# A change to a kernel

A Trainium2 kernel in raw Bass. Each change is traced through the code before it is run; then its result is given, and at the end why.

## The inputs

From the reference program:

~~~python
kernel_name = 'mk_decoder_preln_d1_seqx_r8_06d996'
~~~

The reference program's inputs, by name, type and shape:

~~~text
x: float32 [4, 256, 256]
ctx_1024: float32 [4, 256, 128]
L0_attn_Wq: float32 [256, 256]
L0_attn_Wk: float32 [256, 256]
L0_attn_Wv: float32 [256, 256]
L0_attn_Wo: float32 [256, 256]
L0_xattn_Wq: float32 [128, 128]
L0_xattn_bq: float32 [128]
L0_xattn_Wk: float32 [128, 128]
L0_xattn_bk: float32 [128]
L0_ffn_router_w: float32 [256, 64]
L0_ffn_router_bias: float32 [64]
L0_ffn_wg: float32 [64, 256, 64]
L0_ffn_wu: float32 [64, 256, 64]
L0_ffn_wd: float32 [64, 64, 256]
L0_ffn_swg: float32 [2, 256, 256]
L0_ffn_swu: float32 [2, 256, 256]
L0_ffn_swd: float32 [2, 256, 256]
~~~

## The kernel

This version passes the check below. Parts that the changes do not touch are left out, as marked.

~~~python
from contextlib import ExitStack
import concourse.bass as bass
from concourse import mybir
P = 128
ALU = mybir.AluOpType
ACT = mybir.ActivationFunctionType
F32 = mybir.dt.float32
BF16 = mybir.dt.bfloat16
I32 = mybir.dt.int32
U32 = mybir.dt.uint32
AX = mybir.AxisListType
HEADS = 16
EPS = 1e-5
TOP = 4
MASKED = -1e30
PARTS = 6
MISC_BANKS = 4
GROUP = 8
Y_SLOTS = 4
PT_SLOTS = 8
ROW_SLOTS = TOP
SKIPPED = 8192
def head(k, h):
    stages = [("probs", k, h)]
    if h % 2 == 1:
        stages.append(("causal", k, h // 2))
    if h % 4 == 1 and h > 4:
        stages.append(("pv", k, h // 4 - 1))
    return stages
def stage_order(batches):
    last = batches - 1
    order = [("ln1_stats", 0), ("ln1_apply", 0), ("x_turn", 0), ("qk", 0, 0), ("stack_parts", 0, 0), ("qk", 0, 1), ("stack_parts", 0, 1),
             ("x_weights",)]
# ... lines 34 to 44 left out
        after = {0: [("o_turn", k - 2)], 2: [("wo", k - 2), ("ln2_stats", k - 2)], 5: [("ln2_apply", k - 2)], 6: [("ln2_turn", k - 2)],
                 8: [("xattn", k - 2), ("ln3_stats", k - 2)], 11: [("ln3_apply", k - 2)], 12: [("ln3_turn", k - 2)],
                 14: [("router", k - 2)], 15: [("router_exp", k - 2)]}
# ... lines 48 to 55 left out
        if k >= 1:
            order.append(("pv", k - 1, HEADS // 4 - 1))
    a, b = last - 1, last
    order += [("m_turn", b), ("o_back", a, 0), ("o_back", a, 1), ("ctx_turn", b), ("o_turn", a), ("hot", a - 1), ("ctx_qk", b)]
    after = {0: [("choose", a - 1)], 1: [("wo", a), ("ln2_stats", a)], 3: [("energy", b)], 5: [("energy_exp", b)], 6: [("ln2_apply", a)], 7: [("ln2_turn", a)],
             8: [("att_scale", b)], 10: [("xattn", a), ("ln3_stats", a)], 12: [("att_turn", b)], 15: [("ln3_apply", a)]}
    for h in range(HEADS):
        order += head(b, h) + after.get(h, [])
    order += [("pv", b, HEADS // 4 - 1), ("ln3_turn", a), ("o_back", b, 0), ("o_back", b, 1), ("router", a), ("o_turn", b), ("router_exp", a),
              ("wo", b), ("ln2_stats", b), ("hot", a), ("sh_up", 0), ("ln2_apply", b), ("choose", a), ("ln2_turn", b), ("xattn", b),
              ("ln3_stats", b), ("sh_up", 1), ("ln3_apply", b), ("ln3_turn", b), ("router", b), ("router_exp", b), ("hot", b), ("sh_up", 2),
              ("choose", b),
              ("rank",), ("starts",), ("tiles",), ("positions",)]
    order += [("rows", 0), ("sh_up", 3), ("rows", 1)] + [("sh_down", T) for T in range(4)] + [("rows", 2)]
    for j in range(4):
        order += [("sh_up", 4 + j), ("rows", 3 + j)]
    order += [("rows", 7)] + [("sh_down", T) for T in range(4, 8)]
    return order
IN_MISC = ("x_weights", "x_turn", "qk", "v", "m_turn", "ctx_turn", "ctx_qk", "stack", "energy", "att_turn",
           "o_back", "o_turn", "wo", "ln2_turn", "xattn", "ln3_turn", "router", "pv", "sh_down", "rank", "starts", "tiles")
def decoder_layer(nc, x, ctx, wq, wk, wv, wo, xwq, xbq, xwk, xbk, rw, rb, wg, wu, wd, swg, swu, swd, out):
    B, S, D = x.shape
    C = ctx.shape[2]
    E, _, F = wg.shape
    SH, _, HS = swg.shape
    DK = D // HEADS
    N = B * S
    NT = N // P
    TB = S // P
    DC = D // P
    HC = SH * HS // P
    PAIRS = N * TOP
    MAX_TILES = -(-(PAIRS // P + E) // GROUP) * GROUP
    MIN_LAST = (PAIRS // P - 1) // GROUP
    MAX_LAST = MAX_TILES // GROUP - 1
    ROW = D + 2
    SCALE = float(DK) ** -0.5
    assert TB == 2 and DC == 2 and C == P and HEADS * DK == D and F * 2 == P and D == 2 * P and HC == 4
    ORDER = stage_order(B)
    NORM = {s[0][:3] + str(s[1]): i for i, s in enumerate([s for s in ORDER if s[0].endswith("_stats")])}
    MISC = {s: i for i, s in enumerate([s for s in ORDER if s[0] in IN_MISC])}
    with ExitStack() as stack:
        def sb(name, shape, dt=F32):
            return stack.enter_context(nc.sbuf_tensor("sb_" + name, shape, dt))
        def sem(name):
            return stack.enter_context(nc.semaphore(name))
        def bank(name):
            return stack.enter_context(nc.psum_tensor("ps_" + name, [P, 512], F32))
        score_banks = [bank("s0"), bank("s1")]
        prob_banks = [bank("p0"), bank("p1")]
        misc = [bank(f"m{i}") for i in range(MISC_BANKS)]
        rows_dram = nc.dram_tensor("rows_scratch", (PAIRS + P, ROW), F32, kind="Internal").ap()
        y_dram = nc.dram_tensor("y_scratch", (PAIRS, D), F32, kind="Internal").ap()
        shared_region = sb("attention_or_down", [P, E * D])
        at = [0]
        def part(words):
            at[0] += words
            return shared_region[:, at[0] - words:at[0]]
# ... lines 114 to 132 left out
        chosen = sb("chosen", [P, NT, TOP, E], BF16)
        o_t = sb("o_t", [P, 4, S])
        tok = sb("tok", [P, TB, D])
        feat = sb("feat", [P, DC, S])
# ... lines 137 to 157 left out
        ones_b = sb("ones_b", [P, P], BF16)
        ones = sb("ones", [P, P])
        before = sb("before", [E, E])
# ... lines 161 to 183 left out
        top_f = sb("top_f", [P, TB, 8])
        r_max = sb("r_max", [P, 2])
        r_sum = sb("r_sum", [P, 2])
        top_s = sb("top_s", [P, TB, TOP])
        top_sum = sb("top_sum", [P, 2])
        chose = sb("chose", [P, NT, E], BF16)
        cnt = sb("cnt", [E, 8])
        cnt_i = sb("cnt_i", [E, 1], I32)
        cnt_q = sb("cnt_q", [P, 1], I32)
        wide = o_flat[0:E, 0:3 * P].rearrange("p (r c) -> p r c", r=3)
        in_tile = o_flat[0:E, 384:384 + 2 * MAX_TILES].rearrange("p (r c) -> p r c", r=2)
        tile_f = o_flat[:, 640:640 + 2 * MAX_TILES].rearrange("p (r c) -> p r c", r=2)
        rank_sb = feat[:, :, :].rearrange("p c t -> p (c t)").rearrange("p (t e) -> p t e", t=NT)
        penalty = sb("penalty", [P, MAX_TILES])
        tile_i = sb("tile_i", [P, 2 * MAX_TILES + 1], I32)
        pos_i = sb("pos_i", [P, NT * TOP], I32)
        prod = tok[:, :, :].rearrange("p t (k e) -> p t k e", k=TOP)
        exp_hot = wq_flat[:, 1024:1536].rearrange("p (t k e) -> p t k e", t=TB, k=TOP)
        pos_f = sb("pos_f", [P, NT * TOP])
        row_in = early[:, 0:GROUP * ROW].rearrange("p (s r) -> p s r", s=GROUP)
        y_out = o_flat[:, 0:Y_SLOTS * D].rearrange("p (s n) -> p s n", s=Y_SLOTS)
        xt_in = wq_flat[:, 0:2 * D].rearrange("p (s c t) -> p s c t", s=2, c=DC)
        sil_in = wq_flat[:, 512:640].rearrange("p (s f) -> p s f", s=2)
        h_in = wq_flat[:, 640:768].rearrange("p (s f) -> p s f", s=2)
        ht_in = wq_flat[0:F, 768:1024].rearrange("p (s t) -> p s t", s=2)
# ... lines 209 to 215 left out
        ctx_in = sem("ctx_in")
        misc_full = [sem(f"misc_full{i}") for i in range(MISC_BANKS)]
        misc_free = [sem(f"misc_free{i}") for i in range(MISC_BANKS)]
        (consts, ident_ok, var_ok, rstd_ok, ln1_ok, tok_ok, feat_ok, xt_ok, part1_ok, rest_ok, part2_ok, stk_ok, stk3_ok, stk_used,
         v_ok, stack_ok_d, stack_ok_a, m_part_ok, mt_ok, m_rows, dve, pool, act) = map(sem, (
             "consts", "ident_ok", "var_ok", "rstd_ok", "ln1_ok", "tok_ok", "feat_ok", "xt_ok", "part1_ok", "rest_ok", "part2_ok",
             "stk_ok", "stk3_ok", "stk_used", "v_ok", "stack_ok_d", "stack_ok_a", "m_part_ok", "mt_ok", "m_rows",
             "dve", "pool", "act"))
        (scores_full, scores_used, probs_full, probs_used, causal_ok, pv_done, ot_ok, ctxt_ok, ctxqk_ok, emax_ok, esum_ok, att_ok,
         attt_ok, res_ok, flatt_ok, logits_ok, expd_ok, chose_ok, info_ok) = map(sem, (
             "scores_full", "scores_used", "probs_full", "probs_used", "causal_ok", "pv_done", "ot_ok", "ctxt_ok", "ctxqk_ok",
             "emax_ok", "esum_ok", "att_ok", "attt_ok", "res_ok", "flatt_ok", "logits_ok", "expd_ok", "chose_ok", "info_ok"))
        (up_full, sil_ok, hid_ok, down_done, count_ok, span_ok, tiles_ok, pos_ok, iota_ok, xwt_ok) = map(sem, (
            "up_full", "sil_ok", "hid_ok", "down_done", "count_ok", "span_ok", "tiles_ok", "pos_ok", "iota_ok", "xwt_ok"))
        erec_ok, hot_ok, exp_hot_ok = map(sem, ("erec_ok", "hot_ok", "exp_hot_ok"))
        rows_filled = sem("rows_filled")
        row_sent = [sem(f"row_sent{i}") for i in range(ROW_SLOTS)]
        row_here = [sem(f"row_here{i}") for i in range(GROUP)]
        y_sent = [sem(f"y_sent{i}") for i in range(Y_SLOTS)]
        (turned, xt_here, gu_done, sil_here, h_here, h_turned, ht_here, y_done, y_here, pair_here) = map(sem, (
            "turned", "xt_here", "gu_done", "sil_here", "h_here", "h_turned", "ht_here", "y_done", "y_here", "pair_here"))
        y_loaded = [sem(f"y_loaded{T}") for T in range(NT)]
        sum_ok, stored = sem("sum_ok"), sem("stored")
        def misc_take(eng, s):
            i = MISC[s]
            if i >= MISC_BANKS:
                eng.wait_ge(misc_free[i % MISC_BANKS], i // MISC_BANKS)
            return misc[i % MISC_BANKS]
        def misc_wait(eng, s):
            i = MISC[s]
            eng.wait_ge(misc_full[i % MISC_BANKS], i // MISC_BANKS + 1)
            return misc[i % MISC_BANKS]
        def full(s):
            return misc_full[MISC[s] % MISC_BANKS]
        def free(s):
            return misc_free[MISC[s] % MISC_BANKS]
        def as_bf16(b):
            return b[:, :].bitcast(BF16)
        def key_blocks(blocks, h):
            v = blocks.rearrange("p (a c) -> p a c", a=3)
            return (v[:, 1::-1, :], v[:, 2, :]) if h % 2 == 0 else (v[:, 1:3, :], v[:, 0, :])
        block = stack.enter_context(nc.Block())
        NG = HEADS // 4
        @block.sync
        def _(sp):
# ... lines 261 to 268 left out
            sp.dma_start(x_bias[:, 1:2], xbk.rearrange("(p o) -> p o", o=1)).then_inc(xb_in, 16)
            sp.dma_start(w_o[:, :, :], wo.rearrange("(c p) n -> p c n", p=P)).then_inc(wo_in, 16)
            sp.dma_start(r_w[:, :, :], rw.rearrange("(c p) n -> p c n", p=P)).then_inc(r_in, 16)
            sp.dma_start(r_bias[:, :], rb.rearrange("(o e) -> o e", o=1).broadcast_to([P, E])).then_inc(r_in, 16)
# ... lines 273 to 277 left out
            def load_experts(n):
                nonlocal loads
                for e0, i, w in late[loads:loads + n]:
                    sp.dma_start(gate_up[:, e0:e0 + 8, i, :], w[e0:e0 + 8].rearrange("e (p c) f -> p e (c f)", p=P)).then_inc(gu_in, 16)
                loads += n
# ... lines 283 to 297 left out
            for i in range(ROW_SLOTS):
                sp.wait_ge(row_sent[i], 16 * NT * TOP // ROW_SLOTS)
            sp.wait_ge(tail_in, 16)
            sp.wait_ge(tiles_ok, 1)
            sp.wait_ge(down_done, NT)
            last = nc.sync.value_load(tile_i[0:1, 2 * MAX_TILES:2 * MAX_TILES + 1], min_val=MIN_LAST, max_val=MAX_LAST)
            groups = last + 1
            def load_rows(j, i):
                first = nc.sync.value_load(tile_i[0:1, bass.ds(i + MAX_TILES, 1)], min_val=0, max_val=PAIRS)
                if not isinstance(i, int):
                    sp.wait_ge(turned, i - GROUP + 1)
                    sp.wait_ge(pair_here, i - GROUP + 1)
                sp.dma_start(row_in[:, j, :], rows_dram[bass.ds(first, P), :]).then_inc(row_here[j], 16)
# ... lines 311 to 320 left out
            for T in range(NT):
                sp.wait_ge(sum_ok, T + 1)
                b, t = divmod(T, TB)
                sp.dma_start(out[b, t * P:(t + 1) * P, :], xres[:, T, :]).then_inc(stored, 16)
            sp.wait_ge(stored, 16 * NT)
        @block.tensor
        def _(pe):
            def turn(dst, src, idm, s, last):
                ins = pe.transpose(dst, src, idm)
                if last:
                    ins.then_inc(full(s), 1)
            def turn_feat(s, src):
                b = misc_take(pe, s)
                for c in range(DC):
                    for t in range(TB):
                        turn(b[:, (c * TB + t) * P:(c * TB + t + 1) * P], src[:, t, c * P:(c + 1) * P], ident[:, :], s,
                             c == DC - 1 and t == TB - 1)
            pe.wait_ge(ident_ok, 1)
            for s in ORDER:
# ... lines 340 to 348 left out
                elif stage == "qk":
# ... lines 350 to 354 left out
                    for c in range(DC):
                        ins = pe.matmul(b[:, :], x_t[:, c, t * P:(t + 1) * P], w_qkv[:, c, 0:2 * D], start=c == 0, stop=c == DC - 1)
                    ins.then_inc(full(s), 1)
                elif stage == "v":
                    b = misc_take(pe, s)
                    for t in range(TB):
                        for c in range(DC):
                            ins = pe.matmul(b[:, t * D:(t + 1) * D], x_t[:, c, t * P:(t + 1) * P], w_qkv[:, c, 2 * D:3 * D],
                                            start=c == 0, stop=c == DC - 1)
                    ins.then_inc(full(s), 1)
                elif stage == "stack":
                    k, t, xx, half = a
# ... lines 367 to 371 left out
                    for i in range(8):
                        ins = pe.transpose(b[0:PARTS * DK, i * P:(i + 1) * P],
                                           stk[t][:, xx, half * 8 + i, :, :].rearrange("p r d -> p (r d)"), ident_b[:, :])
                    ins.then_inc(full(s), 1)
                elif stage == "scores":
                    k, h = a
# ... lines 378 to 384 left out
                    R = PARTS * DK
                    pe.matmul(b[:, 0:2 * P], sq[0:R, 0, h, P:2 * P], sq[0:R, 1, h, :], start=True, stop=False, skip_group_check=True)
                    pe.matmul(b[:, 2 * P:3 * P], sq[0:R, 0, h, 0:P], sq[0:R, 1, h, 0:P], start=False, stop=False, skip_group_check=True)
                    pe.matmul(b[:, P:3 * P], ident_b[:, :], mask_b[:, :, :].rearrange("p a b -> p (a b)"),
                              start=False, stop=True, skip_group_check=True).then_inc(scores_full, 1)
                elif stage == "m_turn":
                    k, = a
# ... lines 392 to 395 left out
                elif stage == "probs":
# ... lines 397 to 403 left out
                    R = PARTS * DK + 3
                    first, second = key_blocks(b[:, 0:3 * P], h)
                    pe.matmul(first, sq[0:R, 1, h, 0:P], sq[0:R, 0, h, :], start=True, stop=True, skip_group_check=True)
                    pe.matmul(second, sq[0:R, 1, h, P:2 * P], sq[0:R, 0, h, P:2 * P], start=False, stop=True,
                              skip_group_check=True).then_inc(probs_full, 1)
                elif stage == "pv":
                    k, g = a
# ... lines 411 to 418 left out
                    for j in range(4):
                        h = 4 * g + j
                        ins = pe.matmul(b[32 * j:32 * j + 32, P:2 * P], v_ones[k % 2][:, 1, h, :], key_blocks(pt[:, h % PT_SLOTS, :], h)[1],
                                        start=False, stop=True, skip_group_check=True)
                    ins.then_inc(full(s), 1)
                elif stage == "o_back":
                    k, t = a
# ... lines 426 to 433 left out
                elif stage == "wo":
# ... lines 435 to 439 left out
                    for t in range(TB):
                        for c in range(DC):
                            ins = pe.matmul(b[:, t * D:(t + 1) * D], feat[:, c, t * P:(t + 1) * P], w_o[:, c, :], start=c == 0, stop=c == DC - 1)
                    ins.then_inc(full(s), 1)
                elif stage == "ln2_turn":
                    pe.wait_ge(tok_ok, 2 * a[0] + 2)
# ... lines 446 to 452 left out
                elif stage == "ctx_qk":
                    k, = a
                    pe.wait_ge(ctxt_ok, k + 1)
                    if k == 0:
                        pe.wait_ge(xwt_ok, 1)
                    b = misc_take(pe, s)
                    for i in range(2):
                        ins = pe.matmul(b[:, i * S:(i + 1) * S], x_wt[:, i, :], ctx_t, start=True, stop=True)
                    ins.then_inc(full(s), 1)
                elif stage == "energy":
                    k, = a
                    pe.wait_ge(ctxqk_ok, k + 1)
                    b = misc_take(pe, s)
                    for t in range(TB):
                        ins = pe.matmul(b[:, t * S:(t + 1) * S], ctx_qk[:, 0, t * P:(t + 1) * P], ctx_qk[:, 1, :], start=True, stop=True)
                    ins.then_inc(full(s), 1)
                elif stage == "att_turn":
                    pe.wait_ge(att_ok, a[0] + 1)
                    turn_feat(s, att)
                elif stage == "xattn":
# ... lines 473 to 476 left out
                    for t in range(TB):
                        for c in range(DC):
                            ins = pe.matmul(b[:, t * S:(t + 1) * S], feat[:, c, t * P:(t + 1) * P], att_t[:, k % 2, c, :],
                                            start=c == 0, stop=c == DC - 1)
                    ins.then_inc(full(s), 1)
                elif stage == "ln3_turn":
                    pe.wait_ge(ln1_ok, B + a[0] + 1)
                    turn_feat(s, flat[:, a[0] * TB:(a[0] + 1) * TB, :])
                elif stage == "router":
# ... lines 486 to 490 left out
                    for t in range(TB):
                        T = k * TB + t
                        for c in range(DC):
                            ins = pe.matmul(b[:, t * E:(t + 1) * E], flat_t[:, c, T * P:(T + 1) * P], r_w[:, c, :], start=c == 0, stop=c == DC - 1)
                    ins.then_inc(full(s), 1)
                elif stage == "sh_up":
                    i, = a
# ... lines 498 to 504 left out
                    if i >= 2:
                        pe.wait_ge(hid_ok, i - 1)
                    bg, bu = (score_banks, prob_banks)[i % 2]
                    for b, w in ((bg, sh_g), (bu, sh_u)):
                        for c in range(DC):
                            ins = pe.matmul(b[:, :], w[:, c, j * P:(j + 1) * P], flat_t[:, c, tokens * 512:(tokens + 1) * 512],
                                            start=c == 0, stop=c == DC - 1)
                    ins.then_inc(up_full, 1)
                elif stage == "sh_down":
                    T, = a
                    if T == 0:
                        pe.wait_ge(shd_in, 16 * SH)
                    pe.wait_ge(hid_ok, HC * (T // 4 + 1))
                    b = misc_take(pe, s)
                    for j in range(HC):
                        ins = pe.matmul(b[:, 0:D], hid[:, j, (T % 4) * P:(T % 4 + 1) * P], sh_d[:, j, :], start=j == 0, stop=j == HC - 1)
                    ins.then_inc(full(s), 1)
                elif stage == "rank":
                    pe.wait_ge(chose_ok, B)
                    b = misc_take(pe, s)
                    for T in range(NT):
                        pe.matmul(b[:, T * E:(T + 1) * E], before_b[:, :], chose[:, T, :], start=T == 0, stop=False, skip_group_check=True)
                        for T2 in range(T):
                            ins = pe.matmul(b[:, T * E:(T + 1) * E], ones_b[:, :], chose[:, T2, :], start=False, stop=T2 == NT - 2,
                                            skip_group_check=True)
                    ins.then_inc(full(s), 1)
                elif stage == "starts":
                    b = misc_take(pe, s)
                    for T in range(NT):
                        ins = pe.matmul(b[0:E, 0:1], chose[:, T, :], ones_b[:, 0:1], start=T == 0, stop=T == NT - 1)
                    ins.then_inc(count_ok, 1)
                    pe.wait_ge(span_ok, 1)
                    pe.matmul(b[0:E, 0:1], upto[:, :], cnt[:, 1:2], start=True, stop=True)
                    pe.matmul(b[0:E, 1:2], before[:, :], cnt[:, 0:1], start=True, stop=True)
                    pe.matmul(b[:, 64:64 + E], wide[:, 0, :], before[:, :], start=True, stop=True).then_inc(full(s), 1)
                elif stage == "tiles":
                    pe.wait_ge(span_ok, 2)
                    b = misc_take(pe, s)
                    M = MAX_TILES
                    pe.matmul(b[:, 0:M], ones[0:E, :], in_tile[:, 0, :], start=True, stop=True)
                    pe.matmul(b[:, M:2 * M], wide[:, 1, :], in_tile[:, 1, :], start=True, stop=True)
                    pe.matmul(b[:, 2 * M:3 * M], wide[:, 2, :], in_tile[:, 1, :], start=True, stop=True)
                    pe.matmul(b[:, 3 * M:3 * M + 1], ones[0:E, :], cnt[:, 1:2], start=True, stop=True).then_inc(full(s), 1)
            pe.wait_ge(tiles_ok, 1)
            for i in range(MISC_BANKS):
                pe.wait_ge(misc_free[i], len([u for u in MISC.values() if u % MISC_BANKS == i]))
            pe.wait_ge(hid_ok, 2 * HC)
            pe.wait_ge(gu_in, 16 * 2 * (E // 8))
            pe.wait_ge(dw_in, 16 * (E // 16))
# ... lines 554 to 557 left out
            def read_expert(j, i):
                nc.tensor.reg_load(expert[j], tile_i[0:1, bass.ds(i, 1)])
            def expert_of(j):
                return nc.tensor.snap(expert[j], min_val=0, max_val=E - 1)
            def turn_rows(q, j, i):
                pe.wait_ge(row_here[j], q * 16 + 16)
                rows = row_in[:, j, 0:D].rearrange("p (m c) -> p c m", c=DC)
                pe.transpose(xt_b[j % 2][:, 0:P], rows[:, 0, :], ident[:, :])
                pe.transpose(xt_b[j % 2][:, P:2 * P], rows[:, 1, :], ident[:, :]).then_inc(turned, 1)
            def gate_and_up(j, i):
                e = expert_of(j)
                pe.wait_ge(xt_here, i + 1)
                b = gu_b[j % 2]
                for c in range(DC):
                    ins = pe.matmul(b[:, 0:2 * F], xt_in[:, j % 2, c, :], gate_up[:, bass.ds(e, 1), :, c * F:(c + 1) * F],
                                    start=c == 0, stop=c == DC - 1)
                ins.then_inc(gu_done, 1)
            def turn_h(j, i):
                here = i + 1 if isinstance(i, int) else nc.tensor.to_reg(i + 1)
                pe.wait_ge(tiles_ok, 1)
                pe.wait_ge(h_here, here)
                pe.transpose(ht_b[j % 2][0:F, 0:P], h_in[:, j % 2, :], ident[:, :]).then_inc(h_turned, 1)
            def down(j, i):
                e = expert_of(j)
                pe.wait_ge(ht_here, i + 1)
                if not isinstance(i, int) or i >= 2:
                    pe.wait_ge(y_here, i - 1)
                pe.matmul(y_b[j % 2][:, 0:D], ht_in[:, j % 2, :], down_w[:, bass.ds(e, 1), :], start=True, stop=True).then_inc(y_done, 1)
            for j in range(GROUP):
                read_expert(j, j)
# ... lines 588 to 610 left out
        def _(eng):
            A = nc.scalar
            def load_context(b_):
                eng.dma_start(ctx_sb, ctx[b_].rearrange("(t p) c -> p t c", p=P)).then_inc(ctx_in, 16)
            load_context(0)
            for s in ORDER:
# ... lines 617 to 626 left out
                if stage == "x_weights":
                    b = misc_wait(eng, s)
                    A.copy(x_wt[:, :, :], b[:, 0:2 * C].rearrange("p (x c) -> p x c", x=2)).then_inc(xwt_ok, 1)
                    eng.wait_ge(xwt_ok, 1)
                    eng.sem_inc(free(s), 1)
                elif stage == "x_turn":
# ... lines 633 to 682 left out
                elif stage == "pv":
# ... lines 684 to 686 left out
                    if g == 0 and k >= 1:
                        misc_wait(eng, ("o_back", k - 1, 1))
                    A.copy(o_t[:, g, :], b[:, 0:S]).then_inc(ot_ok, 1)
                    eng.wait_ge(ot_ok, NG * k + g + 1)
                    eng.sem_inc(free(s), 1)
                elif stage in ("o_turn", "ln2_turn"):
# ... lines 693 to 695 left out
                    if n >= 2:
                        misc_wait(eng, ("wo", k) if stage == "ln2_turn" else ("xattn", k - 1))
                    A.copy(feat[:, :, :], b[:, :].rearrange("p (c t) -> p c t", c=DC)).then_inc(feat_ok, 1)
                    eng.wait_ge(feat_ok, n)
                    eng.sem_inc(free(s), 1)
# ... lines 701 to 739 left out
                elif stage == "att_turn":
                    k, = a
                    b = misc_wait(eng, s)
                    if k >= 2:
                        misc_wait(eng, ("xattn", k - 2))
                    A.copy(att_t[:, k % 2, :, :], b[:, :].rearrange("p (c m) -> p c m", c=DC)).then_inc(attt_ok, 1)
                    eng.wait_ge(attt_ok, k + 1)
# ... lines 747 to 761 left out
                elif stage == "sh_up":
# ... lines 763 to 766 left out
                    b = (score_banks, prob_banks)[i % 2][0]
                    A.activation(sil[:, i % 2, :], b[:, :], ACT.Silu).then_inc(sil_ok, 1)
                elif stage == "rows":
                    T, = a
                    if T == 0:
                        eng.wait_ge(info_ok, B)
                        misc_wait(eng, ("xattn", B - 1))
                    for slot in range(TOP):
                        if T >= 1:
                            eng.wait_ge(row_sent[slot], 16 * T)
                        A.copy(row_out[:, slot, 0:D], flat[:, T, :])
                        A.copy(row_out[:, slot, D:ROW], pair_info[:, T * TOP + slot, :]).then_inc(rows_filled, 1)
            eng.wait_ge(tiles_ok, 1)
            last = nc.scalar.value_load(tile_i[0:1, 2 * MAX_TILES:2 * MAX_TILES + 1], min_val=MIN_LAST, max_val=MAX_LAST)
            groups = last + 1
            gu_b, y_b = prob_banks, misc[2:4]
            SENT = 16 * GROUP // Y_SLOTS
            def silu(j, i):
                eng.wait_ge(gu_done, i + 1)
                if not isinstance(i, int) or i >= 2:
                    eng.wait_ge(h_here, i - 1)
                A.activation(sil_in[:, j % 2, :], gu_b[j % 2][:, 0:F], ACT.Silu).then_inc(sil_here, 1)
            def weigh(q, j, i):
                eng.wait_ge(y_done, i + 1)
                if not isinstance(i, int) or i >= Y_SLOTS:
                    eng.wait_ge(y_sent[j % Y_SLOTS], q * SENT + j // Y_SLOTS * 16)
                A.activation(y_out[:, j % Y_SLOTS, :], y_b[j % 2][:, 0:D], ACT.Copy, scale=pair_w[:, j:j + 1]).then_inc(y_here, 1)
# ... lines 794 to 810 left out
        def _(eng):
            V = nc.vector
            steps = [0]
            def then(ins):
                steps[0] += 1
                ins.then_inc(dve, 1)
                eng.wait_ge(dve, steps[0])
            def stats(kind, k):
                for t in range(TB):
                    ins = V.bn_stats(bn[:, kind, t, :], xres[:, k * TB + t, :])
                then(ins)
                for t in range(TB):
                    ins = V.bn_aggr(mv[:, kind, t, :], bn[:, kind, t, :])
                then(ins)
                V.tensor_scalar(shift[:, kind, :], mv[:, kind, :, 0], -1.0, None, ALU.mult)
                V.tensor_scalar(mv[:, kind, :, 1], mv[:, kind, :, 1], EPS, None, ALU.add).then_inc(var_ok, 1)
            for s in ORDER:
                stage, a = s[0], s[1:]
# ... lines 829 to 851 left out
                    def three(v):
                        return v.unsqueeze(2).to_broadcast([P, HEADS, 3, DK])
                    def two(v):
                        return v.unsqueeze(2).to_broadcast([P, HEADS, 2, DK])
# ... lines 856 to 889 left out
                elif stage == "o_back":
# ... lines 891 to 893 left out
                    if t == 0 and k >= 1:
                        misc_wait(eng, ("ln2_turn", k - 1))
                    then(V.reciprocal(o_rec[:, :], heads[:, :, DK]))
                    ins = V.tensor_tensor(tok[:, t, :].rearrange("p (h d) -> p h d", h=HEADS), heads[:, :, 0:DK],
# ... lines 898 to 908 left out
                elif stage == "energy":
                    k, = a
                    b = misc_wait(eng, s)
                    then(V.reduce_max(e_max[:, 0:2], b[:, :].rearrange("p (t n) -> p t n", t=TB), AX.X))
                    V.tensor_scalar(e_max[:, 2:4], e_max[:, 0:2], -1.0, None, ALU.mult).then_inc(emax_ok, 1)
                elif stage == "att_scale":
                    k, = a
                    eng.wait_ge(esum_ok, k + 1)
                    V.reciprocal(e_sum[:, 2:4], e_sum[:, 0:2]).then_inc(erec_ok, 1)
                elif stage == "router":
# ... lines 919 to 924 left out
                    then(V.reduce_max(r_max[:, :], logits[:, :, :], AX.X))
                    V.tensor_scalar(r_max[:, :], r_max[:, :], -1.0, None, ALU.mult).then_inc(logits_ok, 1)
                    then(V.tensor_tensor(biased[:, :, :], logits[:, :, :], r_bias[:, :].unsqueeze(1).to_broadcast([P, TB, E]), ALU.add))
                    for t in range(TB):
# ... lines 929 to 934 left out
                elif stage == "hot":
                    k, = a
                    T0 = k * TB
                    eng.wait_ge(iota_ok, 1)
                    for t in range(TB):
                        ins = V.tensor_tensor(chosen[:, T0 + t, :, :], iota_e[:, :].unsqueeze(1).to_broadcast([P, TOP, E]),
# ... lines 941 to 959 left out
                elif stage == "sh_up":
                    i, = a
                    tokens, j = divmod(i, HC)
                    eng.wait_ge(sil_ok, i + 1)
                    if i == HC:
                        misc_wait(eng, ("sh_down", 3))
                    b = (score_banks, prob_banks)[i % 2][1]
                    V.tensor_tensor(hid[:, j, :], b[:, :], sil[:, i % 2, :], ALU.mult).then_inc(hid_ok, 1)
                elif stage == "sh_down":
                    T, = a
                    b = misc_wait(eng, s)
                    then(V.tensor_tensor(xres[:, T, :], b[:, 0:D], xres[:, T, :], ALU.add))
                    eng.sem_inc(free(s), 1)
                    eng.sem_inc(down_done, 1)
                elif stage == "rank":
                    b = misc_wait(eng, s)
                    then(V.tensor_copy(rank_sb[:, :, :], b[:, :].rearrange("p (t e) -> p t e", t=NT)))
                    eng.sem_inc(free(s), 1)
                elif stage == "starts":
                    bi = MISC[s] % MISC_BANKS
                    b = misc[bi]
                    eng.wait_ge(count_ok, 1)
                    then(V.tensor_copy(cnt[:, 0:1], b[0:E, 0:1]))
                    then(V.tensor_scalar(cnt_i[:, :], cnt[:, 0:1], float(P - 1), None, ALU.add))
                    then(V.tensor_scalar(cnt_i[:, :], cnt_i[:, :], P.bit_length() - 1, None, ALU.arith_shift_right))
                    V.tensor_copy(cnt[:, 1:2], cnt_i[:, :])
                    then(V.tensor_scalar(wide[:, 0, :], ones[0:E, :], cnt[:, 0:1], None, ALU.mult))
                    eng.sem_inc(span_ok, 1)
                    misc_wait(eng, s)
                    then(V.tensor_copy(cnt[:, 2:4], b[0:E, 0:2]))
                    then(V.tensor_tensor(rank_sb[:, :, :], rank_sb[:, :, :],
                                         b[:, 64:64 + E].unsqueeze(1).to_broadcast([P, NT, E]), ALU.add))
                    eng.sem_inc(free(s), 1)
                    then(V.tensor_tensor(cnt[:, 4:5], cnt[:, 2:3], cnt[:, 1:2], ALU.subtract))
                    then(V.tensor_scalar(cnt[:, 5:6], cnt[:, 4:5], float(P), None, ALU.mult))
                    V.tensor_tensor(cnt[:, 6:7], cnt[:, 3:4], cnt[:, 5:6], ALU.subtract)
                    then(V.tensor_tensor(cnt[:, 7:8], cnt[:, 0:1], cnt[:, 5:6], ALU.add))
                    for i in range(2):
                        V.tensor_scalar(wide[:, 1 + i, :], ones[0:E, :], cnt[:, 6 + i:7 + i], None, ALU.mult)
                    V.tensor_scalar(in_tile[:, 0, :], iota_t[0:E, :], cnt[:, 2:3], None, ALU.is_ge)
                    then(V.tensor_scalar(in_tile[:, 1, :], iota_t[0:E, :], cnt[:, 4:5], None, ALU.is_ge))
                    then(V.tensor_tensor(in_tile[:, 1, :], in_tile[:, 1, :], in_tile[:, 0, :], ALU.subtract))
                    eng.sem_inc(span_ok, 1)
                elif stage == "tiles":
                    M = MAX_TILES
                    b = misc_wait(eng, s)
                    V.tensor_scalar(tile_i[:, 0:M], b[:, 0:M], float(E - 1), None, ALU.min)
                    V.scalar_tensor_tensor(out=tile_f[:, 0, :], in0=iota_t[:, :], scalar=float(P), in1=b[:, M:2 * M], op0=ALU.mult, op1=ALU.add)
                    V.scalar_tensor_tensor(out=tile_f[:, 1, :], in0=iota_t[:, :], scalar=-float(P), in1=b[:, 2 * M:3 * M], op0=ALU.mult, op1=ALU.add)
                    then(V.tensor_scalar(cnt_q[:, :], b[:, 3 * M:3 * M + 1], -1.0, None, ALU.add))
                    eng.sem_inc(free(s), 1)
                    V.tensor_scalar(tile_i[:, 2 * M:2 * M + 1], cnt_q[:, :], GROUP.bit_length() - 1, None, ALU.arith_shift_right)
                    V.tensor_scalar(tile_i[:, M:2 * M], tile_f[:, 0, :], float(PAIRS), None, ALU.min)
                    then(V.tensor_scalar(penalty[:, :], tile_f[:, 1, :], iota_p[:, 0:1], float(SKIPPED), ALU.is_le, ALU.mult))
                    eng.sem_inc(tiles_ok, 1)
                elif stage == "positions":
                    for T in range(NT):
                        buf = prod[:, T % 2]
                        if T >= 2:
                            eng.wait_ge(dve, steps[0])
                        then(V.tensor_tensor(buf, chosen[:, T, :, :], rank_sb[:, T, :].unsqueeze(1).to_broadcast([P, TOP, E]), ALU.mult))
                        ins = V.reduce_sum(pos_f[:, T * TOP:(T + 1) * TOP], buf, AX.X)
                        if T == NT - 1:
                            then(ins)
                    V.tensor_copy(pos_i[:, :], pos_f[:, :]).then_inc(pos_ok, 1)
            xt_b, gu_b, ht_b = score_banks, prob_banks, misc[0:2]
            last = nc.vector.value_load(tile_i[0:1, 2 * MAX_TILES:2 * MAX_TILES + 1], min_val=MIN_LAST, max_val=MAX_LAST)
            groups = last + 1
            def take_rows(q, j, i):
                eng.wait_ge(row_here[j], q * 16 + 16)
                if not isinstance(i, int):
                    eng.wait_ge(y_sent[j % Y_SLOTS], q * (16 * GROUP // Y_SLOTS) + 16 * (j // Y_SLOTS - 1))
                V.tensor_copy(pair_w[:, j:j + 1], row_in[:, j, D + 1:D + 2])
                V.tensor_tensor(pair_i[:, j:j + 1], row_in[:, j, D:D + 1], penalty[:, bass.ds(i, 1)], ALU.add).then_inc(pair_here, 1)
            def keep_turned(j, i):
                eng.wait_ge(turned, i + 1)
                V.tensor_copy(xt_in[:, j % 2, :, :], xt_b[j % 2][:, 0:2 * P].rearrange("p (c t) -> p c t", c=DC)).then_inc(xt_here, 1)
            def hidden(j, i):
                eng.wait_ge(sil_here, i + 1)
                V.tensor_tensor(h_in[:, j % 2, :], gu_b[j % 2][:, F:2 * F], sil_in[:, j % 2, :], ALU.mult).then_inc(h_here, 1)
            def keep_h(j, i):
                eng.wait_ge(h_turned, i + 1)
                if not isinstance(i, int) or i >= 2:
                    eng.wait_ge(y_done, i - 1)
                V.tensor_copy(ht_in[:, j % 2, :], ht_b[j % 2][0:F, 0:P]).then_inc(ht_here, 1)
# ... lines 1045 to 1062 left out
            for T in range(NT):
                eng.wait_ge(y_loaded[T], 16)
                then(V.tensor_tensor(y_back[:, T, 0:2, :], y_back[:, T, 0:2, :], y_back[:, T, 2:4, :], ALU.add))
                then(V.tensor_tensor(y_back[:, T, 0, :], y_back[:, T, 0, :], y_back[:, T, 1, :], ALU.add))
                V.tensor_tensor(xres[:, T, :], xres[:, T, :], y_back[:, T, 0, :], ALU.add).then_inc(sum_ok, 1)
        @block.gpsimd
        def _(eng):
            G = nc.gpsimd
            steps = [0]
            def then(ins):
                steps[0] += 1
                ins.then_inc(pool, 1)
                eng.wait_ge(pool, steps[0])
            G.memset(neg_half[:, :], -0.5)
            then(G.memset(ident[:, :], 0.0))
# ... lines 1078 to 1098 left out
            def iotas():
                G.iota(iota_e[:, :], pattern=[[1, E]], base=0, channel_multiplier=0, allow_small_or_imprecise_dtypes=True)
                G.iota(iota_t[:, :], pattern=[[1, MAX_TILES]], base=0, channel_multiplier=0, allow_small_or_imprecise_dtypes=True)
                G.iota(iota_p[:, :], pattern=[[0, 1]], base=0, channel_multiplier=1, allow_small_or_imprecise_dtypes=True)
                then(G.iota(pair_info[:, :, 0].rearrange("p (t k) -> p t k", t=NT), pattern=[[P * TOP, NT], [1, TOP]], base=0,
                            channel_multiplier=TOP, allow_small_or_imprecise_dtypes=True))
                eng.sem_inc(iota_ok, 1)
            norm = 0
            for s in ORDER:
                stage, a = s[0], s[1:]
                if stage in ("ln1_stats", "ln2_stats", "ln3_stats"):
# ... lines 1110 to 1112 left out
                    then(G.tensor_tensor(rstd[:, kind, :], mv[:, kind, :, 1], neg_half[:, :], ALU.pow))
                    G.tensor_tensor(shift[:, kind, :], shift[:, kind, :], rstd[:, kind, :], ALU.mult).then_inc(rstd_ok, 1)
                    if norm == 1:
                        constants()
# ... lines 1117 to 1133 left out
                    eng.wait_ge(expd_ok, k + 1)
                    eng.wait_ge(hot_ok, k + 1)
                    for t in range(TB):
                        ins = G.tensor_tensor(exp_hot[:, t], chosen[:, T0 + t, :, :], expd[:, t, :].unsqueeze(1).to_broadcast([P, TOP, E]), ALU.mult)
                    ins.then_inc(exp_hot_ok, 1)
                elif stage == "causal":
                    k, i = a
                    eng.wait_ge(probs_used, k * HEADS + 2 * i + 2)
                    lo = (2 * i) % PT_SLOTS
                    v = pt[:, lo:lo + 2, :].rearrange("p s c -> p (s c)")[:, P:5 * P].rearrange("p (a c) -> p a c", a=4)
                    G.affine_select(out=v, in_=v, pattern=[[0, 4], [1, P]], compare_op=ALU.is_ge, fill=0.0, base=0,
                                    channel_multiplier=-1).then_inc(causal_ok, 1)
            eng.wait_ge(pos_ok, 1)
            for n in range(NT * TOP):
                slot = n % ROW_SLOTS
                eng.wait_ge(rows_filled, n + 1)
                G.indirect_dma_start(rows_dram, bass.IndirectOffsetOnAxis(pos_i[:, n:n + 1], 0), row_out[:, slot, :], None) \
                    .then_inc(row_sent[slot], 16)
            last = nc.gpsimd.value_load(tile_i[0:1, 2 * MAX_TILES:2 * MAX_TILES + 1], min_val=MIN_LAST, max_val=MAX_LAST)
            groups = last + 1
            bound = nc.gpsimd.to_reg(PAIRS - 1)
            def send(j, i):
                here = i + 1 if isinstance(i, int) else nc.gpsimd.to_reg(i + 1)
                eng.wait_ge(pos_ok, 1)
                eng.wait_ge(y_here, here)
                G.indirect_dma_start(y_dram, bass.IndirectOffsetOnAxis(pair_i[:, j:j + 1], 0), y_out[:, j % Y_SLOTS, :], None,
                                     bounds_check=bound, oob_is_err=False).then_inc(y_sent[j % Y_SLOTS], 16)
            for j in range(GROUP):
                send(j, j)
            with eng.Fori(1, groups) as q:
                for j in range(GROUP):
                    send(j, q * GROUP + j)
_INS = ['x', 'ctx_1024', 'L0_attn_Wq', 'L0_attn_Wk', 'L0_attn_Wv', 'L0_attn_Wo', 'L0_xattn_Wq', 'L0_xattn_bq', 'L0_xattn_Wk',
        'L0_xattn_bk', 'L0_ffn_router_w', 'L0_ffn_router_bias', 'L0_ffn_wg', 'L0_ffn_wu', 'L0_ffn_wd', 'L0_ffn_swg', 'L0_ffn_swu',
        'L0_ffn_swd']
def kernel(**inputs):
# ... lines 1170 to 1174 left out
    for name in _INS:
        a = np.ascontiguousarray(inputs[name])
        arrays[f"in_{name}"] = a
        args.append(nc.dram_tensor(f"in_{name}", a.shape, mybir.dt.from_np(a.dtype), kind="ExternalInput").ap())
    args.append(nc.dram_tensor("out_0", arrays["in_x"].shape, F32, kind="ExternalOutput").ap())
# ... lines 1180 to 1183 left out
~~~

## The check

Each version is built for the chip and then run in the instruction-level simulator with its race detector on. The run must end, and the outputs must be finite and agree with the reference within bounds. A version can fail by a data race, a semaphore race, a deadlock, NaN or inf, wrong values, a read of memory that it has not written, or a refusal by the build. The simulator fills memory that was never written with NaN and refuses most reads of bytes that still belong to an earlier tile.

## Change 1, to the kernel above

~~~diff
--- before.py
+++ after.py
@@ -65,14 +65,14 @@
               ("wo", b), ("ln2_stats", b), ("hot", a), ("sh_up", 0), ("ln2_apply", b), ("choose", a), ("ln2_turn", b), ("xattn", b),
               ("ln3_stats", b), ("sh_up", 1), ("ln3_apply", b), ("ln3_turn", b), ("router", b), ("router_exp", b), ("hot", b), ("sh_up", 2),
               ("choose", b),
-              ("rank",), ("starts",), ("tiles",), ("positions",)]
-    order += [("rows", 0), ("sh_up", 3), ("rows", 1)] + [("sh_down", T) for T in range(4)] + [("rows", 2)]
-    for j in range(4):
-        order += [("sh_up", 4 + j), ("rows", 3 + j)]
-    order += [("rows", 7)] + [("sh_down", T) for T in range(4, 8)]
+              ("rank",), ("counts",), ("starts",)]
+    order += [("positions", 0), ("rows", 0), ("positions", 1), ("sh_up", 3), ("rows", 1), ("positions", 2), ("positions", 3), ("sh_down", 0),
+              ("positions", 4), ("positions", 5), ("sh_down", 1), ("positions", 6), ("positions", 7), ("sh_down", 2), ("sh_down", 3), ("rows", 2),
+              ("sh_up", 4), ("spans",), ("rows", 3), ("sh_up", 5), ("tiles",), ("rows", 4),
+              ("sh_up", 6), ("rows", 5), ("sh_up", 7), ("rows", 6)] + [("sh_down", T) for T in range(4, 8)] + [("rows", 7)]
     return order
 IN_MISC = ("x_weights", "x_turn", "qk", "v", "m_turn", "ctx_turn", "ctx_qk", "stack", "energy", "att_turn",
-           "o_back", "o_turn", "wo", "ln2_turn", "xattn", "ln3_turn", "router", "pv", "sh_down", "rank", "starts", "tiles")
+           "o_back", "o_turn", "wo", "ln2_turn", "xattn", "ln3_turn", "router", "pv", "sh_down", "rank", "counts", "spans", "tiles")
 def decoder_layer(nc, x, ctx, wq, wk, wv, wo, xwq, xbq, xwk, xbk, rw, rb, wg, wu, wd, swg, swu, swd, out):
     B, S, D = x.shape
     C = ctx.shape[2]
@@ -193,7 +193,6 @@
         wide = o_flat[0:E, 0:3 * P].rearrange("p (r c) -> p r c", r=3)
         in_tile = o_flat[0:E, 384:384 + 2 * MAX_TILES].rearrange("p (r c) -> p r c", r=2)
         tile_f = o_flat[:, 640:640 + 2 * MAX_TILES].rearrange("p (r c) -> p r c", r=2)
-        rank_sb = feat[:, :, :].rearrange("p c t -> p (c t)").rearrange("p (t e) -> p t e", t=NT)
         penalty = sb("penalty", [P, MAX_TILES])
         tile_i = sb("tile_i", [P, 2 * MAX_TILES + 1], I32)
         pos_i = sb("pos_i", [P, NT * TOP], I32)
@@ -225,8 +224,8 @@
          attt_ok, res_ok, flatt_ok, logits_ok, expd_ok, chose_ok, info_ok) = map(sem, (
              "scores_full", "scores_used", "probs_full", "probs_used", "causal_ok", "pv_done", "ot_ok", "ctxt_ok", "ctxqk_ok",
              "emax_ok", "esum_ok", "att_ok", "attt_ok", "res_ok", "flatt_ok", "logits_ok", "expd_ok", "chose_ok", "info_ok"))
-        (up_full, sil_ok, hid_ok, down_done, count_ok, span_ok, tiles_ok, pos_ok, iota_ok, xwt_ok) = map(sem, (
-            "up_full", "sil_ok", "hid_ok", "down_done", "count_ok", "span_ok", "tiles_ok", "pos_ok", "iota_ok", "xwt_ok"))
+        (up_full, sil_ok, hid_ok, down_done, span_ok, tiles_ok, pos_ok, iota_ok, xwt_ok) = map(sem, (
+            "up_full", "sil_ok", "hid_ok", "down_done", "span_ok", "tiles_ok", "pos_ok", "iota_ok", "xwt_ok"))
         erec_ok, hot_ok, exp_hot_ok = map(sem, ("erec_ok", "hot_ok", "exp_hot_ok"))
         rows_filled = sem("rows_filled")
         row_sent = [sem(f"row_sent{i}") for i in range(ROW_SLOTS)]
@@ -525,20 +524,24 @@
                     for T in range(NT):
                         pe.matmul(b[:, T * E:(T + 1) * E], before_b[:, :], chose[:, T, :], start=T == 0, stop=False, skip_group_check=True)
                         for T2 in range(T):
-                            ins = pe.matmul(b[:, T * E:(T + 1) * E], ones_b[:, :], chose[:, T2, :], start=False, stop=T2 == NT - 2,
-                                            skip_group_check=True)
+                            pe.matmul(b[:, T * E:(T + 1) * E], ones_b[:, :], chose[:, T2, :], start=False, stop=False, skip_group_check=True)
+                elif stage == "counts":
+                    b = misc_take(pe, s)
+                    for T in range(NT):
+                        ins = pe.matmul(b[0:E, 0:1], chose[:, T, :], ones_b[:, 0:1], start=T == 0, stop=T == NT - 1)
                     ins.then_inc(full(s), 1)
                 elif stage == "starts":
-                    b = misc_take(pe, s)
-                    for T in range(NT):
-                        ins = pe.matmul(b[0:E, 0:1], chose[:, T, :], ones_b[:, 0:1], start=T == 0, stop=T == NT - 1)
-                    ins.then_inc(count_ok, 1)
                     pe.wait_ge(span_ok, 1)
+                    b = misc[MISC[("rank",)] % MISC_BANKS]
+                    pe.matmul(b[:, :], wide[:, 0, :], before[:, :].unsqueeze(1).to_broadcast([E, NT, E]), start=False, stop=True,
+                              skip_group_check=True).then_inc(full(("rank",)), 1)
+                elif stage == "spans":
+                    pe.wait_ge(span_ok, 2)
+                    b = misc_take(pe, s)
                     pe.matmul(b[0:E, 0:1], upto[:, :], cnt[:, 1:2], start=True, stop=True)
-                    pe.matmul(b[0:E, 1:2], before[:, :], cnt[:, 0:1], start=True, stop=True)
-                    pe.matmul(b[:, 64:64 + E], wide[:, 0, :], before[:, :], start=True, stop=True).then_inc(full(s), 1)
+                    pe.matmul(b[0:E, 1:2], before[:, :], cnt[:, 0:1], start=True, stop=True).then_inc(full(s), 1)
                 elif stage == "tiles":
-                    pe.wait_ge(span_ok, 2)
+                    pe.wait_ge(span_ok, 3)
                     b = misc_take(pe, s)
                     M = MAX_TILES
                     pe.matmul(b[:, 0:M], ones[0:E, :], in_tile[:, 0, :], start=True, stop=True)
@@ -971,24 +974,19 @@
                     then(V.tensor_tensor(xres[:, T, :], b[:, 0:D], xres[:, T, :], ALU.add))
                     eng.sem_inc(free(s), 1)
                     eng.sem_inc(down_done, 1)
-                elif stage == "rank":
-                    b = misc_wait(eng, s)
-                    then(V.tensor_copy(rank_sb[:, :, :], b[:, :].rearrange("p (t e) -> p t e", t=NT)))
-                    eng.sem_inc(free(s), 1)
-                elif stage == "starts":
-                    bi = MISC[s] % MISC_BANKS
-                    b = misc[bi]
-                    eng.wait_ge(count_ok, 1)
+                elif stage == "counts":
+                    b = misc_wait(eng, s)
                     then(V.tensor_copy(cnt[:, 0:1], b[0:E, 0:1]))
+                    eng.sem_inc(free(s), 1)
+                    then(V.tensor_scalar(wide[:, 0, :], ones[0:E, :], cnt[:, 0:1], None, ALU.mult))
+                    eng.sem_inc(span_ok, 1)
                     then(V.tensor_scalar(cnt_i[:, :], cnt[:, 0:1], float(P - 1), None, ALU.add))
                     then(V.tensor_scalar(cnt_i[:, :], cnt_i[:, :], P.bit_length() - 1, None, ALU.arith_shift_right))
-                    V.tensor_copy(cnt[:, 1:2], cnt_i[:, :])
-                    then(V.tensor_scalar(wide[:, 0, :], ones[0:E, :], cnt[:, 0:1], None, ALU.mult))
+                    then(V.tensor_copy(cnt[:, 1:2], cnt_i[:, :]))
                     eng.sem_inc(span_ok, 1)
-                    misc_wait(eng, s)
+                elif stage == "spans":
+                    b = misc_wait(eng, s)
                     then(V.tensor_copy(cnt[:, 2:4], b[0:E, 0:2]))
-                    then(V.tensor_tensor(rank_sb[:, :, :], rank_sb[:, :, :],
-                                         b[:, 64:64 + E].unsqueeze(1).to_broadcast([P, NT, E]), ALU.add))
                     eng.sem_inc(free(s), 1)
                     then(V.tensor_tensor(cnt[:, 4:5], cnt[:, 2:3], cnt[:, 1:2], ALU.subtract))
                     then(V.tensor_scalar(cnt[:, 5:6], cnt[:, 4:5], float(P), None, ALU.mult))
@@ -1013,15 +1011,14 @@
                     then(V.tensor_scalar(penalty[:, :], tile_f[:, 1, :], iota_p[:, 0:1], float(SKIPPED), ALU.is_le, ALU.mult))
                     eng.sem_inc(tiles_ok, 1)
                 elif stage == "positions":
-                    for T in range(NT):
-                        buf = prod[:, T % 2]
-                        if T >= 2:
-                            eng.wait_ge(dve, steps[0])
-                        then(V.tensor_tensor(buf, chosen[:, T, :, :], rank_sb[:, T, :].unsqueeze(1).to_broadcast([P, TOP, E]), ALU.mult))
-                        ins = V.reduce_sum(pos_f[:, T * TOP:(T + 1) * TOP], buf, AX.X)
-                        if T == NT - 1:
-                            then(ins)
-                    V.tensor_copy(pos_i[:, :], pos_f[:, :]).then_inc(pos_ok, 1)
+                    T, = a
+                    rank_b = misc_wait(eng, ("rank",))
+                    buf = prod[:, T % 2]
+                    then(V.tensor_tensor(buf, chosen[:, T, :, :], rank_b[:, T * E:(T + 1) * E].unsqueeze(1).to_broadcast([P, TOP, E]), ALU.mult))
+                    if T == NT - 1:
+                        eng.sem_inc(free(("rank",)), 1)
+                    then(V.reduce_sum(pos_f[:, T * TOP:(T + 1) * TOP], buf, AX.X))
+                    V.tensor_copy(pos_i[:, T * TOP:(T + 1) * TOP], pos_f[:, T * TOP:(T + 1) * TOP]).then_inc(pos_ok, 1)
             xt_b, gu_b, ht_b = score_banks, prob_banks, misc[0:2]
             last = nc.vector.value_load(tile_i[0:1, 2 * MAX_TILES:2 * MAX_TILES + 1], min_val=MIN_LAST, max_val=MAX_LAST)
             groups = last + 1
@@ -1143,12 +1140,14 @@
                     v = pt[:, lo:lo + 2, :].rearrange("p s c -> p (s c)")[:, P:5 * P].rearrange("p (a c) -> p a c", a=4)
                     G.affine_select(out=v, in_=v, pattern=[[0, 4], [1, P]], compare_op=ALU.is_ge, fill=0.0, base=0,
                                     channel_multiplier=-1).then_inc(causal_ok, 1)
-            eng.wait_ge(pos_ok, 1)
             for n in range(NT * TOP):
                 slot = n % ROW_SLOTS
+                if slot == 0:
+                    eng.wait_ge(pos_ok, n // TOP + 1)
                 eng.wait_ge(rows_filled, n + 1)
                 G.indirect_dma_start(rows_dram, bass.IndirectOffsetOnAxis(pos_i[:, n:n + 1], 0), row_out[:, slot, :], None) \
                     .then_inc(row_sent[slot], 16)
+            eng.wait_ge(tiles_ok, 1)
             last = nc.gpsimd.value_load(tile_i[0:1, 2 * MAX_TILES:2 * MAX_TILES + 1], min_val=MIN_LAST, max_val=MAX_LAST)
             groups = last + 1
             bound = nc.gpsimd.to_reg(PAIRS - 1)
~~~

### Trace

1. The diff, in order.
   - `stage_order`: `rank, counts, starts`, then `positions` split into eight stages mixed with `rows`, `sh_up` and `sh_down`. `spans` follows `sh_up 4` and `tiles` follows `sh_up 5`.
   - `IN_MISC`: `starts` leaves; `counts` and `spans` enter.
   - `rank_sb` (an alias of `feat`) and the semaphore `count_ok` go.
   - PE: `rank` no longer signals. `counts` has its own bank. `starts` adds into the rank bank and signals `full(("rank",))`. `spans` makes two small products. `tiles` waits for `span_ok` 3.
   - Vector: the `rank` copy goes; `counts`, `spans` and per-T `positions` replace the old blocks.
   - GpSimd: `pos_ok` is awaited per T, and `tiles_ok` before its register load.

2. Bank rotation. Let rank have index r. Then counts is r+1, `sh_down 0..3` are r+2..r+5, spans r+6, tiles r+7, `sh_down 4..7` r+8..r+11. Rank shares its bank with `sh_down 2` and `sh_down 4`; counts with `sh_down 3` and 5; spans with `sh_down 0` and 6; tiles with `sh_down 1` and 7. Each new index must bring one `full` and one `free`. Rank: full in `starts`, free at `if T == NT - 1`. Counts, spans and tiles each have one of each. The tail wait `len([u for u in MISC.values() ...])` is therefore reachable and exact.

3. Does the rank bank hold the right sum? Shapes first: the old copy viewed the whole 512-column bank as `t=NT`, so NT*E = 512; the TOP*E = D = 256 view of `prod` gives E = 64, NT = 8. The T=0 matmul has `start=T == 0`, which clears the bits of the bank over all four quadrants (M = 128). At T=1 the first write to columns 64:128 finds clear bits and overwrites, and its T2 write adds. At T=7 one overwrite and seven adds follow. `starts` then writes all 512 columns with `start=False`; every column's bit is set, so it adds. The `counts` matmul with `start=True` lies in another bank, and the Trainium skill's PSUM page limits the clear to one 2 KiB bank. The accumulation holds.

4. Is the `starts` operand legal? `wide[:, 0, :]` is [64, 128] fp32 and `before[:, :]` broadcast is [64, 8, 64] fp32, 512 moving columns into one bank. Fp32 pairs with fp32. `gate_and_up` already streams a several-dimensional moving operand into a two-dimensional output, and `sh_up` already streams 512 columns. The value is the sum over e' of count[e']·before[e', e] for each t: what the old code made in columns 64:128 and added to each T. The terms are integers of at most 8192, exact in fp32.

5. Does anyone read the rank bank before `starts` finishes? Its only readers are `positions`, behind `misc_wait(eng, ("rank",))`. The threshold r//4+1 can be met only by the `starts` increment: the bank's next producer, `sh_down 2`, must first pass `misc_free`. That free follows a completed `then(V.tensor_tensor(...))` at T=7. No bank conflict and no ambiguous increment.

6. `span_ok`. Vector waits for `full(counts)`, copies `cnt[:, 0:1]`, fills `wide` 0 and increments to 1. It then writes `cnt_i` twice, each under `then`, writes `cnt[:, 1:2]` under `then`, and increments to 2. The `spans` stage ends with the retained increment to 3. PE waits 1, 2, 3 in that order. PE `spans` reads columns 0 and 1, both complete at 2. Vector's later `cnt` writes touch columns 2 to 7, and its `wide` writes rows 1 and 2, so nothing PE still reads is overwritten. `in_tile` is completed before 3.

7. Positions by hand. T=0: multiply into `prod[:, 0]`, waited; reduce into `pos_f[:, 0:4]`, waited; copy to `pos_i[:, 0:4]`, raising `pos_ok` to 1. T=1 uses slot 1. T=2 reuses slot 0, whose reduce was waited for. T=7 writes columns 28:32 and raises `pos_ok` to 8. The multiply takes one PSUM input (`rank_b`) and one SBUF input (`chosen`), within the one-PSUM-tensor rule. `prod` lies in `tok`; `starts` is on PE after all earlier `tok` transposes, and PE matmuls complete in program order, so the rank wait covers those reads.

8. GpSimd. At n = 0, 4, ..., 28 it waits for `pos_ok` 1..8, and each scatter reads only columns already written. Vector is writing other columns then. Was anything else carried by the old single `pos_ok` wait? It also implied the finished `tile_i`, which GpSimd loads from. The new `eng.wait_ge(tiles_ok, 1)` stands before `value_load`. In `send`, `pos_ok >= 1` is weaker, but `pair_i` is covered through `y_here`, whose chain starts at the gathered rows, and sync holds those until every `row_sent` is in.

9. Can the interleaving deadlock?
   - PE `sh_up 3` needs `hid_ok` 2, from Vector `sh_up 1`, earlier. ACT does `rows 0` first, which needs no send, then `sh_up 3`. Vector reaches its `sh_up 3` after positions 0 and 1.
   - PE `sh_down 0` and 1 need `hid_ok` 4, then given. Vector consumes 0, does positions 4 and 5, consumes 1, does positions 6 and 7, frees rank. PE `sh_down 2`, waiting on that free, proceeds.
   - ACT `rows 1` and `rows 2` need scatters for T = 0 and 1, so `pos_ok` 2, reached early. ACT `sh_up 4` follows.
   - PE `sh_up 4` needs `hid_ok` 3. PE `spans` needs `span_ok` 2 and `sh_down 0`'s free. Vector `sh_up 4` needs `sh_down 3` and `sil_ok` 5, then runs `spans`.
   - ACT `rows 3` and `sh_up 5` proceed; PE `tiles` needs `span_ok` 3, given before Vector's `sh_up 5`, and `sh_down 1`'s free.
   - PE `sh_up 6` and 7 need `hid_ok` 5 and 6; `sh_down 4` needs 8 and `sh_down 2`'s free. ACT's final `rows 7` waits only on the scatter of row 6.
   No cycle appears.

10. Later `o_flat` use. `in_tile` and `tile_f` are now written later. ACT writes `y_out` over them only after `tiles_ok` and `y_done`. `tiles_ok` follows the PE `tiles` products and the completed `penalty` read of `tile_f`. Closed.

11. Removed names: no printed line still uses `rank_sb`, `count_ok` or `MISC[("starts",)]`. Constants, some sync loads and part of `stage_order` are left out; the verdict does not lean on them.

12. Weighing. No step left a fault. The riskiest new access is Vector's direct read of the rank bank after a mixed bf16 and fp32 accumulation. It is closed by `.then_inc(full(("rank",)), 1)` on the last adding matmul, and by the free at T=7 before `sh_down 2`. The forecast is that the version passes; the remaining doubt is in builder rules for the broadcast moving operand and in unprinted lines.

Verdict before the run: it passes the check (chance of passing: 88 in 100).

### Result

The version passed the check.

## Why change 1 passed

A near version failed with a data race:

~~~text
RaceCondition: Single-core race (core 0)
READ(sb_tile_i) without proper synchronization with prior op WRITE(sb_tile_i) which is DVE instruction #390, but this READ is only synchronized with DVE instructions through #385.
Prior Instruction I-4359 : DVE TensorScalarPtr out=[dt.int32@sb_tile_i_set+192:[[193, 128], [1, 1]]] in=[dt.int32@sb_cnt_q_set:[[1, 128], [1, 1]], 3] op0=AluOpType.arith_shift_right reverse0=False op1=AluOpType.bypass reverse1=False apply_transpose=False is_tensor_scalar_addr=False is_scalar_tensor_tensor=False is_tensor_tensor_scan=False negate_second_output=False 
[cut]
~~~

From that version to this one:

~~~diff
--- before.py
+++ after.py
@@ -1148,4 +1148,5 @@
                 G.indirect_dma_start(rows_dram, bass.IndirectOffsetOnAxis(pos_i[:, n:n + 1], 0), row_out[:, slot, :], None) \
                     .then_inc(row_sent[slot], 16)
+            eng.wait_ge(tiles_ok, 1)
             last = nc.gpsimd.value_load(tile_i[0:1, 2 * MAX_TILES:2 * MAX_TILES + 1], min_val=MIN_LAST, max_val=MAX_LAST)
             groups = last + 1
~~~

The place most easily broken is GpSimd's load of `tile_i[0:1, 2 * MAX_TILES:2 * MAX_TILES + 1]`. In the old order `positions` came after `tiles` on Vector, so the single `eng.wait_ge(pos_ok, 1)` also implied a finished `tile_i`. The change moves all eight `positions` stages before `tiles`, so even `pos_ok` at 8 says nothing about `tile_i`. The added `eng.wait_ge(tiles_ok, 1)` restores the order: `tiles_ok` rises only after `then(...)` on the `penalty` write has waited for that later Vector instruction.

The near version differs by that one line. Its message names the write DVE #390, the `arith_shift_right` from `cnt_q` into offset 192, which is 2 * MAX_TILES with MAX_TILES 32 + 64 = 96. The reader was ordered only through #385. Counting back over the first five of the seven printed Vector compute instructions of `tiles`, the named write being the fifth, #385 is likely the `sh_up` 5 product: PE's `sh_up` 7 waits for `hid_ok` 6, and ACT's last `rows` follows it, reaching GpSimd through `rows_filled`. The printed part of the message does not name the reader, but the differing line orders only what follows it on GpSimd, and there the `value_load` is the only read of `tile_i`.

The deciding rule comes from the code and the message: a wait orders only what precedes its increment. The rank bank holds too, since `full(("rank",))` rises on the last adding matmul.

On a chip. No chip run of this version is shown, and a pass in the simulator leaves that open.

The trace in hindsight. The forecast was right. Step 8 decided it: it asked what the old `pos_ok` wait also carried, named the finished `tile_i`, and closed it with `eng.wait_ge(tiles_ok, 1)`. Step 12 ranked the rank bank as the riskiest access instead, but the reasons given for that bank in steps 3 and 5 hold. The bank indices, the `hid_ok` thresholds and the `span_ok` values 1, 2, 3 recount correctly. The pass settles, for the simulator and build, the doubt about the broadcast moving operand in step 4 and the mixed accumulation in step 3. Steps 7 and 10 lean partly on left-out users of `tok` and `o_flat`.

To carry over. When a producer stage is moved ahead of another on the same engine, list every buffer a consumer read under the old single wait, and check that each one whose writer now comes later is covered before the first read.
